# A change to a kernel

A Trainium2 kernel in raw Bass. Each change is traced through the code before it is run; then its result is given, and at the end why.

## The inputs

The reference program's inputs, by name, type and shape:

~~~text
x: float32 [16, 256, 256]
ctx_1024: float32 [16, 120, 256]
L0_attn_W_KQV: float32 [768, 256]
L0_attn_W_O: float32 [256, 256]
L0_xattn_Wq: float32 [256, 256]
L0_xattn_bq: float32 [256]
L0_xattn_Wk: float32 [256, 256]
L0_xattn_bk: float32 [256]
L0_xattn_Wv: float32 [256, 256]
L0_xattn_bv: float32 [256]
L0_xattn_Wo: float32 [256, 256]
L0_xattn_bo: float32 [256]
L0_ffn_Wq: float32 [256, 512]
L0_ffn_bq: float32 [512]
L0_ffn_K1: float32 [64, 32]
L0_ffn_K2: float32 [64, 32]
L0_ffn_W_up: float32 [16384, 256]
L0_ffn_W_down: float32 [16384, 256]
L1_attn_ocr_context: float32 [4, 512, 256]
L1_attn_Wq: float32 [256, 256]
L1_attn_bq: float32 [256]
L1_attn_Wk: float32 [256, 256]
L1_attn_bk: float32 [256]
L1_attn_Wv: float32 [256, 256]
L1_attn_bv: float32 [256]
L1_attn_Wo: float32 [256, 256]
L1_attn_bo: float32 [256]
L1_attn_ocr_bias: float32 [256]
L1_xattn_w_cq: float32 [256]
L1_xattn_b_cq: float32 []
L1_xattn_w_c: float32 [256]
L1_xattn_b_c: float32 []
L1_xattn_w_q: float32 [256]
L1_xattn_b_q: float32 []
L1_xattn_W_l: float32 [256, 1024]
L1_xattn_b_l: float32 [256]
L1_ffn_W1: float32 [8, 256, 1024]
L1_ffn_b1: float32 [8, 1024]
L1_ffn_W2: float32 [8, 1024, 256]
L1_ffn_b2: float32 [8, 256]
L1_ffn_Wr: float32 [256, 8]
L1_ffn_br: float32 [8]
~~~

## The kernel

This version passes the check below. Parts that the changes do not touch are left out, as marked.

~~~python
from contextlib import ExitStack
import concourse.bass as bass
import numpy as np
from concourse import mybir
P = 128
ALU = mybir.AluOpType
ACT = mybir.ActivationFunctionType
AX = mybir.AxisListType
F32 = mybir.dt.float32
BF16 = mybir.dt.bfloat16
U32 = mybir.dt.uint32
I32 = mybir.dt.int32
F16 = mybir.dt.float16
B, S, D = 16, 256, 256
CTX = 120
HEADS, HD = 16, 16
# ... lines 17 to 19 left out
TILES = B * TT
DC = D // P
EPS = 1e-5
def wait(eng, sem, value):
    if isinstance(value, int) and value <= 0:
        return
    eng.wait_ge(sem, value)
class Steps:
    def __init__(self, eng, sem):
        self.eng, self.sem, self.n = eng, sem, 0
    def link(self, instruction):
        self.n += 1
        instruction.then_inc(self.sem, 1)
        self.eng.wait_ge(self.sem, self.n)
# ... lines 34 to 37 left out
class Room:
# ... lines 39 to 45 left out
    def sb(self, name, shape, dt=F32):
        return self.ctx.enter_context(self.nc.sbuf_tensor(f"{self.stage}_{name}", shape, dt))
    def ps(self, name, shape, dt=F32):
        return self.ctx.enter_context(self.nc.psum_tensor(f"{self.stage}_{name}", shape, dt))
    def sem(self, name):
        self.sems.append(self.nc.alloc_semaphore(f"{self.stage}_{name}"))
        return self.sems[-1]
# ... lines 53 to 65 left out
def norm_stage(nc, name, x_all, mean, rstd):
    with ExitStack() as ctx:
# ... lines 68 to 83 left out
        def _(dve):
# ... lines 85 to 97 left out
            steps.link(nc.vector.tensor_tensor(t0[:], guess[:], guess[:], ALU.mult))
            steps.link(nc.vector.tensor_tensor(root[:], t0[:], var[:], ALU.mult))
            steps.link(nc.vector.tensor_scalar(t0[:], root[:], -0.5, 1.5, ALU.mult, ALU.add))
            steps.link(nc.vector.tensor_tensor(rstd[:], guess[:], t0[:], ALU.mult))
def attention_stage(nc, kind, x_all, mean, rstd, ident, d):
    rope = kind == "causal"
    cross = kind == "cross"
    KN = CTX if cross else P
    KT = 1 if cross else TT
# ... lines 107 to 119 stand in the diff
    qcol = {q: sum(seen[i] for i in range(q)) for q in range(TT)}
    COLS = sum(S - qfrom[k] for k in range(KT))
    REACH = 2
    near = {k: (max(0, k * P - REACH), min(S, (k + 1) * P + REACH)) for k in range(KT)}
# ... lines 124 to 131 stand in the diff
        nload = len(w) + 2
        if rope:
            tab = {n: sb(n, [P, S]) for n in ("cosq", "sinq", "cosk", "sink")}
# ... lines 135 to 141 stand in the diff
            bk = sb("bk", [P, DC])
            bv = sb("bv", [P, D])
            bo = sb("bo", [P, D])
            nload += 4
        if kind == "band":
            bias2 = sb("bias2", [P, DC])
            band = sb("band", [P, TT, S])
            nload += 2
        if cross:
            nload += 1
            ctx_sb = sb("ctx", [P, B, D])
            ctx_one = sb("ctx_one", [P, D])
# ... lines 154 to 162 stand in the diff
        nmax = sb("nmax", [P, TT, HEADS])
        nrest = sb("nrest", [CH, S])
        npart = sb("npart", [CH, 2, 3, S], BF16)
        probT = sb("probT", [P, 8, COLS])
        oq = sb("oq", [P, NQUAD, S])
# ... lines 168 to 171 left out
        qscratch = nc.dram_tensor(f"{kind}_qscratch", (2, DC, 6, P, S), BF16).ap()
        kscratch = nc.dram_tensor(f"{kind}_kscratch", (2, DC, 3, P, KS), BF16).ap()
        nscratch = nc.dram_tensor(f"{kind}_nscratch", (2, 2, 3, CH, S), BF16).ap()
        ps_p = ps("ps_p", [P, 2, 512])
# ... lines 176 to 178 left out
        ps_n = ps("ps_n", [P, 512])
        weights = sem("weights")
        ready = sem("ready")
        xn_ready = sem("xn_ready")
        xt_done = sem("xt_done")
# ... lines 184 to 189 stand in the diff
        stacked = [sem(f"stacked{c}") for c in range(DC)]
        v_done = sem("v_done")
        v_used = sem("v_used")
        s1_done = sem("s1_done")
        nmax_ready = sem("nmax_ready")
# ... lines 195 to 205 left out
        spread_done = sem("spread_done")
        on_ready = sem("on_ready")
        y_done = sem("y_done")
        y_used = sem("y_used")
        step = sem("step")
# ... lines 211 to 217 stand in the diff
                if s > 0:
                    e.factor(b, par, s - 1)
                if s == 0:
                    if there(b - 1):
                        e.turn_max(b, par, 1)
# ... lines 223 to 233 left out
                if there(b + 2):
# ... lines 235 to 238 left out
                    if s in PROJECT:
                        e.project(b + 2, par, PROJECT.index(s))
                if s == OUT and there(b - 1):
                    e.out(b - 1)
                if there(b + 1):
                    if s == VALUES:
                        e.values(b + 1, 1 - par)
                    e.find(b + 1, 1 - par, s)
                    if s == CH + 1:
                        e.turn_max(b + 1, 1 - par, 0)
                if s == STACK and there(b + 2):
                    e.stack(b + 2, par, 0)
            e.factor(b, par, HEADS - 1)
            e.end()
        def program(eng, e):
            e.norm(0)
            e.turn(0, 0)
            for j in range(NJ):
# ... lines 257 to 262 left out
            for j in range(NJ):
                e.project(1, 1, j)
            e.stack(1, 1, 0)
            for h in range(HEADS):
                e.find(0, 0, h)
                if h % CH == CH - 1:
                    e.turn_max(0, 0, h // CH)
# ... lines 270 to 296 left out
        def _(sp):
# ... lines 298 to 303 left out
            if rope:
                for n in tab:
                    sp.dma_start(tab[n][:], d[f"{n}"]).then_inc(weights, 16)
# ... lines 307 to 316 left out
                sp.dma_start(band[:], chunks(d["band"])).then_inc(weights, 16)
            def settle(sem, value):
                wait(sp, sem, value)
                sp.wait_ge(weights, 16 * nload)
            class Sync(Part):
# ... lines 322 to 327 stand in the diff
                                         part[:, j, a:a + 1, :].broadcast_to((P, slots, S))).then_inc(parts_out, 16)
                    else:
                        sp.dma_start(kscratch[par, c].rearrange("s p t -> p s t"), part[:, j, :, 0:KS]).then_inc(parts_out, 16)
                def stack(self, b, par, c):
                    settle(parts_out, OUTS * (b + 1))
# ... lines 333 to 338 stand in the diff
                                     by_head(kscratch[par, c, a:a + slots])).then_inc(stacked[c], 16)
                def turn_max(self, b, par, c):
                    settle(n_ready, 2 * b + c + 1)
                    sp.dma_start(nscratch[par, c].rearrange("a h t -> h a t"), npart[:, c, :, :]).then_inc(n_out, 16)
                    settle(n_out, 16 * (2 * b + c + 1))
                    sp.dma_start(qs[ROWS:ROWS + 3, par, c * CH:(c + 1) * CH, :], nscratch[par, c]).then_inc(n_in[c], 16)
            program(sp, Sync())
        @block.tensor
        def _(pe):
            pe.wait_ge(weights, 16 * nload)
            pe.wait_ge(ready, 1)
            def values_before(b):
                return b - 1 if not isinstance(b, int) else min(b, max(1, b - 1))
            class Tensor(Part):
                def turn(self, b, par):
                    pe.wait_ge(xn_ready, b + 1)
                    wait(pe, proj_used, NJ * b)
                    pe.wait_ge(y_used, max(1, b - 2) if isinstance(b, int) else b - 2)
                    for t in range(TT):
                        for c in range(DC):
                            mm = nc.tensor.transpose(ps_p[:, 0, c * S + t * P:c * S + (t + 1) * P],
                                                     xn[:, t, c * P:(c + 1) * P], ident[:])
                    mm.then_inc(xt_done, 1)
                    if cross:
                        wait(pe, v_used, values_before(b))
                        for c in range(DC):
                            mm = nc.tensor.transpose(ps_p[:, 1, c * CTX:(c + 1) * CTX], ctx_one[0:CTX, c * P:(c + 1) * P],
                                                     ident[0:CTX, 0:CTX])
                        mm.then_inc(xt_done, 1)
                def project(self, b, par, j):
                    if j == 0:
                        pe.wait_ge(xt_used, (2 if cross else 1) * (b + 1))
                        wait(pe, v_used, values_before(b))
                    if j >= 2:
# ... lines 373 to 383 stand in the diff
                    if isinstance(b, int) and b in (0, B - 1):
                        pe.wait_ge(proj_used, NJ * (b + 1) - (1 if b == 0 else 0))
                    else:
                        pe.wait_ge(proj_used, NJ * (b + 2) - 1)
                    wait(pe, v_used, b)
                    src = ctxT if cross else xnT
                    for k in range(KT):
                        for c in range(DC):
                            mm = nc.tensor.matmul(ps_p[0:KN, 1, k * D:(k + 1) * D], src[:, par, c, k * KN:(k + 1) * KN],
                                                  w["wv"][:, c, :], start=(c == 0), stop=(c == DC - 1))
                    mm.then_inc(v_done, 1)
                def find(self, b, par, h):
                    if h % CH == 0:
                        pe.wait_ge(stacked[h // CH], STACKED * (b + 1))
                    wait(pe, nmax_ready, HEADS * b + h - 1)
                    for q in range(TT):
                        c0, n = qcol[q], seen[q]
                        mm = nc.tensor.matmul(ps_1[:, h % 2, c0:c0 + n], qs[0:ROWS, par, h, q * P:(q + 1) * P],
                                              ks[0:ROWS, par, h, 0:n], start=True, stop=not rope)
                        if rope:
                            mm = nc.tensor.matmul(ps_1[:, h % 2, c0 + q * P:c0 + (q + 1) * P], ident16[:], mask[:, 0, :],
                                                  start=False, stop=True)
                    mm.then_inc(s1_done, 1)
                def turn_max(self, b, par, c):
                    pe.wait_ge(nmax_ready, HEADS * b + CH * (c + 1))
                    wait(pe, n_ready, 2 * b + c)
                    wait(pe, on_ready, 2 * (b - 1))
                    for t in range(TT):
                        mm = nc.tensor.transpose(ps_n[0:CH, t * P:(t + 1) * P], nmax[:, t, c * CH:(c + 1) * CH], ident[:])
                    mm.then_inc(nt_done, 1)
                def head(self, b, par, h):
                    if h % CH == 0:
                        pe.wait_ge(n_in[h // CH], 16 * (b + 1))
                    wait(pe, p_ready, HEADS * b + h - 1)
                    for k in range(KT):
                        c0, n = kcol[k], S - qfrom[k]
                        mm = nc.tensor.matmul(ps_2[0:KN, h % 2, c0:c0 + n], ks[0:ROWS + 3, par, h, k * KN:(k + 1) * KN],
                                              qs[0:ROWS + 3, par, h, qfrom[k]:S], start=True, stop=not rope)
                        if rope:
# ... lines 423 to 425 left out
                def weigh(self, b, par, j):
                    if j == 0:
                        pe.wait_ge(v_used, b + 1)
                    pe.wait_ge(b_ready if kind == "band" else p_ready, HEADS * b + 4 * j + 4)
# ... lines 430 to 446 left out
                def normalise(self, b):
                    pe.wait_ge(rr_ready, b + 1)
                    for half, bank in enumerate((ps_n, ps_o)):
                        for n in range(2):
                            mm = nc.tensor.matmul(bank[:, n * S:(n + 1) * S], spread[:, 2 * half + n, :], rr[:],
                                                  start=True, stop=True)
                        mm.then_inc(spread_done, 1)
                def out(self, b):
                    pe.wait_ge(on_ready, 2 * (b + 1))
                    pe.wait_ge(proj_used, min(NJ * (b + 4), NJ * B) if isinstance(b, int) else NJ * (b + 4))
                    pe.wait_ge(y_used, b + 1)
                    for t in range(TT):
                        for j in range(NQUAD):
                            mm = nc.tensor.matmul(ps_p[:, 0, t * D:(t + 1) * D], onT[:, j, t * P:(t + 1) * P],
# ... lines 461 to 464 left out
        def _(act):
# ... lines 466 to 468 left out
            class Scalar(Part):
                def turn(self, b, par):
                    act.wait_ge(xt_done, (2 if cross else 1) * b + 1)
                    nc.scalar.activation(xnT[:, par].rearrange("p c s -> p (c s)"), ps_p[:, 0, :], ACT.Copy).then_inc(xt_used, 1)
                    if cross:
                        act.wait_ge(xt_done, 2 * b + 2)
                        nc.scalar.activation(ctxT[:, par].rearrange("p c s -> p (c s)"), ps_p[:, 1, 0:DC * CTX],
# ... lines 476 to 481 stand in the diff
                    wait(act, parts_out, OUTS * b)
                    qk, c = JOBS[j]
                    n = S if qk == 0 else KS
                    for dst in (full[:, j % 2, 0:n], part[:, j, 0, 0:n]):
                        ins = nc.scalar.activation(dst, ps_p[:, (j + 1) % 2, 0:n], ACT.Identity,
                                                   bias=(bq, bk)[qk][:, c:c + 1], scale=(0.25, 1.0)[qk])
                    ins.then_inc(proj_used, 1)
                def values(self, b, par):
                    if not rope:
# ... lines 491 to 493 left out
                    for k in range(KT):
                        ins = nc.scalar.activation(va[:, par, k, :, 0:HD],
                                                   ps_p[:, 1, k * D:(k + 1) * D].rearrange("p (h e) -> p h e", h=HEADS),
                                                   ACT.Copy)
                    ins.then_inc(v_used, 1)
                def head(self, b, par, h):
                    act.wait_ge(s2_done, HEADS * b + h + 1)
                    wait(act, pv_done, NQUAD * b + h // 4 - 1)
                    nc.scalar.activation(probT[0:KN, h % 8, :], ps_2[0:KN, h % 2, 0:COLS], ACT.Exp).then_inc(p_ready, 1)
                def weigh(self, b, par, j):
                    act.wait_ge(pv_done, NQUAD * b + j + 1)
                    if j == 0:
                        wait(act, on_ready, 2 * b)
                    nc.scalar.activation(oq[:, j, :], ps_o[:, 0:S], ACT.Copy).then_inc(oq_ready, 1)
            program(act, Scalar())
        @block.gpsimd
        def _(pool):
# ... lines 511 to 519 stand in the diff
                    pool.wait_ge(rest_ready, NJ * b + j + 1)
                    nc.gpsimd.tensor_tensor(part[:, j, 2, 0:n], rest[:, 0:n], part[:, j, 1, 0:n],
                                            ALU.subtract).then_inc(split_ready, 1)
            program(pool, Pool())
        @block.vector
        def _(dve):
            dve.wait_ge(weights, 16 * nload)
            steps = Steps(dve, step)
            if rope:
                steps.link(nc.vector.tensor_copy(ident16[:], ident[:]))
                steps.link(nc.vector.tensor_copy(mask[:], maskf[:]))
            else:
                if kind == "band":
                    steps.link(nc.vector.tensor_tensor(bq[:], bq[:], bias2[:], ALU.add))
                steps.link(nc.vector.tensor_scalar(bq[:], bq[:], 0.25, None, ALU.mult))
            nc.vector.memset(ks[ROWS:ROWS + 3, :, :, :], 1.0).then_inc(y_used, 1)
# ... lines 536 to 538 left out
            class Vector(Part):
                def norm(self, b):
                    wait(dve, xt_done, (2 if cross else 1) * b)
                    for t in range(TT):
                        ins = nc.vector.tensor_scalar(xn[:, t, :], x_all[:, b * TT + t, :], mean[:, b * TT + t, :],
                                                      rstd[:, b * TT + t, :], ALU.subtract, ALU.mult)
                    if cross:
                        ins = nc.vector.tensor_copy(ctx_one[0:CTX, :], ctx_sb[0:CTX, b, :])
                    ins.then_inc(xn_ready, 1)
                def project(self, b, par, j):
                    if not rope:
# ... lines 550 to 565 stand in the diff
                    dve.wait_ge(v_done, b + 1)
                    wait(dve, pv_done, NQUAD * (b - 1))
                    for k in range(KT):
                        ins = nc.vector.tensor_tensor(
                            va[0:KN, par, k, :, 0:HD],
                            ps_p[0:KN, 1, k * D:(k + 1) * D].rearrange("p (h e) -> p h e", h=HEADS),
                            bv[0:KN, :].rearrange("p (h e) -> p h e", h=HEADS), ALU.add)
                    ins.then_inc(v_used, 1)
                def find(self, b, par, h):
                    dve.wait_ge(s1_done, HEADS * b + h + 1)
                    if rope:
# ... lines 577 to 579 left out
                    else:
                        ins = nc.vector.tensor_reduce(nmax[:, :, h],
                                                      ps_1[:, h % 2, 0:TT * KS].rearrange("p (q k) -> p q k", q=TT),
                                                      AX.X, ALU.max, negate=True)
                    ins.then_inc(nmax_ready, 1)
                def turn_max(self, b, par, c):
# ... lines 586 to 589 left out
                    steps.link(nc.vector.tensor_copy(high, ps_n[0:CH, 0:S]))
                    nc.vector.tensor_tensor(nrest[:], ps_n[0:CH, 0:S], high, ALU.subtract)
                    steps.link(nc.vector.tensor_tensor(middle, ps_n[0:CH, 0:S], high, ALU.subtract))
                    nc.vector.tensor_tensor(low, nrest[:], middle, ALU.subtract).then_inc(n_ready, 1)
                def factor(self, b, par, h):
                    if kind != "band":
                        return
                    dve.wait_ge(p_ready, HEADS * b + h + 1)
                    for k in range(KT):
                        lo, hi = near[k]
                        e = probT[:, h % 8, kcol[k] + lo:kcol[k] + hi]
                        ins = nc.vector.tensor_tensor(e, e, band[:, k, lo:hi], ALU.mult)
# ... lines 602 to 605 left out
                def normalise(self, b):
                    wait(dve, y_done, b)
                    for half, bank in enumerate((ps_n, ps_o)):
                        dve.wait_ge(spread_done, 2 * b + half + 1)
                        nc.vector.tensor_tensor(onT[:, 2 * half:2 * half + 2, :], oq[:, 2 * half:2 * half + 2, :],
                                                bank[:].rearrange("p (j s) -> p j s", j=2), ALU.mult).then_inc(on_ready, 1)
                def out(self, b):
                    dve.wait_ge(y_done, b + 1)
                    wait(dve, y_used, b + 1)
                    for t in range(TT):
                        src = ps_p[:, 0, t * D:(t + 1) * D]
                        if not rope:
                            steps.link(nc.vector.tensor_tensor(ytmp[:, t, :], src, bo[:], ALU.add))
                            src = ytmp[:, t, :]
                        xt = x_all[:, b * TT + t, :]
                        ins = nc.vector.tensor_tensor(xt, src, xt, ALU.add)
# ... lines 622 to 625 left out
NQ = 8
HALF = 32
# ... lines 628 to 642 left out
def peer_stage(nc, x_all, mean, rstd, ident, d):
    with ExitStack() as ctx:
        r = Room(nc, ctx, "peer")
        sb, ps, sem = r.sb, r.ps, r.sem
        SEL = NQ * TOP
        wq = sb("wq", [P, DC, 2 * NQ * HALF])
# ... lines 649 to 678 left out
        rest = sb("rest", [P, 2, P])
# ... lines 680 to 723 left out
        def _(sp):
            sp.dma_start(wq[:], d["peer_wq"].rearrange("(c p) n -> p c n", p=P)).then_inc(loaded, 16)
            for dst, name in ((bq, "peer_bq"), (keys, "peer_keys"), (iota, "iota")):
                sp.dma_start(dst[:], d[name]).then_inc(loaded, 16)
# ... lines 728 to 744 left out
        def _(pe):
# ... lines 746 to 792 left out
            def turn_uvw(t):
                pe.wait_ge(uvw_ready, t + 1)
                pe.wait_ge(q_used, min(t + 2, TILES) if isinstance(t, int) else t + 2)
# ... lines 796 to 830 left out
            def rest():
# ... lines 832 to 834 left out
        def _(act):
            act.wait_ge(loaded, 16 * NLOAD)
            def take_x(t, par):
                act.wait_ge(xt_done, t + 1)
                nc.scalar.activation(xnT[:, par, :, :].rearrange("p c s -> p (c s)"), ps_q[:, 0:DC * P],
                                     ACT.Copy).then_inc(xt_used, 1)
# ... lines 841 to 845 left out
            def take_s(t):
                act.wait_ge(s_done, t + 1)
                wait(act, halves_done, t)
                nc.scalar.activation(s[:].rearrange("p g k -> p (g k)"), ps_s[:].rearrange("p a k -> p (a k)"),
                                     ACT.Copy).then_inc(s_used, 1)
# ... lines 851 to 857 left out
            def take_code(t):
                act.wait_ge(cand_ready, t + 1)
                nc.scalar.activation(code[:].rearrange("p h n j -> p (h n) j"),
                                     cand[:, 1].rearrange("p h n -> p (h n)").unsqueeze(2).broadcast_to((P, NQ * NPAD, 2)),
                                     ACT.Copy).then_inc(code_ready, 1)
            def take_uvw(t, par):
# ... lines 864 to 868 left out
                nc.scalar.activation(wT[0:SEL, :], ps_q[0:SEL, 2 * P:3 * P], ACT.Copy).then_inc(uvw_used, 1)
# ... lines 870 to 933 left out
        def _(dve):
# ... lines 935 to 940 left out
            def norm(t):
                wait(dve, xt_done, t)
                nc.vector.tensor_scalar(xn[:], x_all[:, t, :], mean[:, t, :], rstd[:, t, :], ALU.subtract,
                                        ALU.mult).then_inc(xn_ready, 1)
# ... lines 945 to 956 left out
            def weigh(t, par, n):
# ... lines 958 to 961 left out
                nc.vector.tensor_tensor(gs, ps_w[:, n % 2, :].rearrange("p (k v) -> p v k", v=EV), gs,
                                        ALU.mult).then_inc(gw_ready, 1)
# ... lines 964 to 988 left out
            def candidates(t):
                dve.wait_ge(halves_done, t + 1)
                dst, one, two = (x.rearrange("p k h n -> p (k h) n") for x in (cand[:], ranks[:, 0], ranks[:, 1]))
                rows = 2 * NQ
# ... lines 993 to 1021 left out
            def places(t):
# ... lines 1023 to 1027 left out
                nc.vector.tensor_tensor(ew[:], tv[:, :, 0:TOP], tv[:, :, 0:1].broadcast_to((P, NQ, TOP)),
                                        ALU.subtract).then_inc(exp_in, 1)
            def lookup(t):
# ... lines 1031 to 1034 left out
                rows = eq[:].rearrange("p h k n j -> p (h k) (n j)")
# ... lines 1036 to 1099 left out
            def rest():
# ... lines 1101 to 1103 left out
def bidaf_stage(nc, x_all, mean, rstd, ident, d):
    with ExitStack() as ctx:
# ... lines 1106 to 1271 left out
        def _(act):
# ... lines 1273 to 1275 left out
            def take(z, n, b):
# ... lines 1277 to 1279 left out
                nc.scalar.activation(z.qT[:].rearrange("p c s -> p (c s)"), z.p1[:, 0:DC * CTX], ACT.Copy).then_inc(z.t_used, 1)
# ... lines 1281 to 1290 left out
            def take_prob(z, n, b):
                act.wait_ge(z.pt_done, n + 1)
                nc.scalar.activation(z.probT[0:CTX, :], z.p3[0:CTX, 0:S], ACT.Copy).then_inc(z.pt_used, 1)
            def take_a(z, n, b):
                act.wait_ge(z.a_done, n + 1)
                nc.scalar.activation(z.aT[:].rearrange("p c s -> p (c s)"), z.p0[:], ACT.Copy).then_inc(z.a_used, 1)
            each(act, [take, exps, eexp, take_prob, take_a])
        @block.vector
        def _(dve):
# ... lines 1300 to 1334 left out
            def batch_row(z, n, b):
                dve.wait_ge(z.eexp_ready, n + 1)
                steps.link(nc.vector.reciprocal(z.ei[:], z.es[:]))
                nc.vector.tensor_scalar(z.arow[:], z.erow[:], z.ei[:], None, ALU.mult).then_inc(z.arow_ready, 1)
# ... lines 1339 to 1348 left out
            def product(z, n, b):
                dve.wait_ge(z.a_used, n + 1)
                nc.vector.tensor_tensor(z.caT[:], z.aT[:], z.cT[:], ALU.mult).then_inc(z.ca_ready, 1)
# ... lines 1352 to 1364 left out
TOPE = 2
# ... lines 1366 to 1373 left out
def moe_stage(nc, x_all, mean, rstd, ident, d):
    with ExitStack() as ctx:
        r = Room(nc, ctx, "moe")
        sb, ps, sem = r.sb, r.ps, r.sem
# ... lines 1378 to 1400 left out
        slot = sb("slot", [P, TILES, TOPE], I32)
# ... lines 1402 to 1409 left out
        at = 0
# ... lines 1411 to 1420 left out
        at = 0
        full = view(at, TILES, E)
# ... lines 1423 to 1487 left out
        w1_in = [[sem(f"w1_in{p}{half}") for half in range(2)] for p in range(2)]
# ... lines 1489 to 1512 left out
        def tile_step(e, i, par, forward=(True, True), back=True):
# ... lines 1514 to 1549 left out
        def _(sp):
# ... lines 1551 to 1564 left out
            class Sync(Part):
# ... lines 1566 to 1573 left out
                def stream(self, i, par):
                    ex = sp.value_load(expert[0:1, bass.ds(2 * i + par, 1)], min_val=0, max_val=E - 1)
                    for half in range(2):
                        if not isinstance(i, int) or i > 0:
                            after(h_done, 2 * (2 * i + par - 2) + half + 1)
                        sp.dma_start(w1[:, par, half].unsqueeze(1),
                                     w1_rows[:, bass.ds(ex, 1), :, half * HB * P:(half + 1) * HB * P]).then_inc(w1_in[par][half], 16)
# ... lines 1581 to 1608 left out
        def _(pe):
            pe.wait_ge(loaded, 16 * NLOAD)
            pe.wait_ge(const_ready, 1)
            class Tensor(Part):
# ... lines 1613 to 1641 left out
                def hidden(self, i, par):
                    pe.wait_ge(xgt_used, 2 * i + par + 1)
                    for half in range(2):
                        pe.wait_ge(w1_in[par][half], 16 * (i + 1))
                        wait(pe, bias_ready, 2 * (2 * i + par) + half - 1)
# ... lines 1647 to 1685 left out
        def _(act):
            act.wait_ge(loaded, 16 * NLOAD)
            nc.scalar.activation(es[:, 0, :], ident[:, 0:1], ACT.Exp)
            class Scalar(Part):
# ... lines 1690 to 1695 left out
                def route(self, g):
# ... lines 1697 to 1700 left out
                    nc.scalar.activation(rwT[:], ps_x[0:E, :], ACT.Copy).then_inc(rwt_used, 1)
                def turn(self, i, par):
                    act.wait_ge(xgt_done, 2 * i + par + 1)
                    wait(act, h_done, 2 * (2 * i + par - 1))
                    nc.scalar.activation(xgT[:, par].rearrange("p c q -> p (c q)"), ps_x[:, 0:D], ACT.Copy).then_inc(xgt_used, 1)
                def hidden(self, i, par):
                    for half in range(2):
                        act.wait_ge(bias_ready, 2 * (2 * i + par) + half + 1)
# ... lines 1709 to 1715 left out
        def _(pool):
# ... lines 1717 to 1725 left out
            for q in range(PAIRS):
                wait(pool, sum_ready, q - 1)
                for u in range(2):
                    for k in range(TOPE):
                        nc.gpsimd.indirect_dma_start(pair[:, q % 2, u, k, :], None, y_dram,
                                                     bass.IndirectOffsetOnAxis(slot[:, 2 * q + u, k:k + 1], 0)).then_inc(paired[q % 2], 16)
        @block.vector
        def _(dve):
# ... lines 1734 to 1738 left out
            class Vector(Part):
# ... lines 1740 to 1746 left out
                def route(self, g):
# ... lines 1748 to 1754 left out
                    nc.vector.tensor_tensor(ew[:], top[:, :, 0:TOPE], top[:, :, 0:1].broadcast_to((P, GT, TOPE)),
                                            ALU.subtract).then_inc(exp_in, 1)
# ... lines 1757 to 1780 left out
                def hidden(self, i, par):
                    ex = dve.value_load(expert[0:1, bass.ds(2 * i + par, 1)], min_val=0, max_val=E - 1)
                    wait(dve, y_done, 2 * i + par - 1)
                    for half in range(2):
                        dve.wait_ge(h_done, 2 * (2 * i + par) + half + 1)
                        chunks = slice(half * HB, (half + 1) * HB)
                        nc.vector.tensor_tensor(hT[:, par, chunks, :], ps_h[:, half, :].rearrange("p (m q) -> p m q", m=HB),
                                                b1[:, ex, chunks].unsqueeze(2).broadcast_to((P, HB, P)),
# ... lines 1789 to 1797 left out
            nc.vector.tensor_scalar(steps128, iota[:, 0:MAXT], float(P), None, ALU.mult)
            nc.vector.tensor_tensor(below, iota[:, 0:E].unsqueeze(2).broadcast_to((P, E, E)),
                                    iota[:, 0:E].unsqueeze(1).broadcast_to((P, E, E)), ALU.is_gt)
            steps.link(nc.vector.tensor_copy(total, ps_h[:, 1, 0:E]))
            steps.link(nc.vector.tensor_tensor(above, total.unsqueeze(2).broadcast_to((P, E, MAXT)),
                                               steps128.unsqueeze(1).broadcast_to((P, E, MAXT)), ALU.is_gt))
            steps.link(nc.vector.tensor_reduce(ntile, above, AX.X, ALU.add))
            steps.link(nc.vector.tensor_tensor(prior, ntile.unsqueeze(1).broadcast_to((P, E, E)), below, ALU.mult))
            steps.link(nc.vector.tensor_reduce(first, prior, AX.X, ALU.add))
            steps.link(nc.vector.tensor_scalar(start, first, float(P), None, ALU.mult))
            steps.link(nc.vector.tensor_tensor(full, ps_h[:, 0, 0:TILES * E].rearrange("p (t e) -> p t e", e=E),
                                               start.unsqueeze(1).broadcast_to((P, TILES, E)), ALU.add))
            steps.link(nc.vector.tensor_tensor(picked, hot[:], full.unsqueeze(2).broadcast_to((P, TILES, TOPE, E)), ALU.mult))
            steps.link(nc.vector.tensor_reduce(slotf, picked, AX.X, ALU.add))
            steps.link(nc.vector.tensor_copy(slot[:], slotf))
            nc.vector.tensor_scalar(slot_int[:, 0], slot[:], P.bit_length() - 1, None, ALU.logical_shift_right)
            steps.link(nc.vector.tensor_scalar(slot_int[:, 1], slot[:], P - 1, None, ALU.bitwise_and))
            nc.vector.tensor_copy(tilef, slot_int[:, 0])
            steps.link(nc.vector.tensor_copy(rowf, slot_int[:, 1]))
            def place(t):
                for k in range(TOPE):
                    wait(dve, hot_used, TOPE * t + k - 1)
                    nc.vector.tensor_scalar(rowhot[:, k, :], iota[:], rowf[:, t, k:k + 1], None, ALU.is_equal)
                    nc.vector.tensor_scalar(tilehot[:, k, 0, :], iota[:, 0:JT], tilef[:, t, k:k + 1], iota[:, bass.ds(t, 1)],
                                            ALU.is_equal, ALU.mult)
                    nc.vector.tensor_scalar(tilehot[:, k, 1, :], iota[:, 0:JT], tilef[:, t, k:k + 1], pid[:],
                                            ALU.is_equal, ALU.mult).then_inc(hot_ready, 1)
# ... lines 1825 to 1827 left out
            steps.link(nc.vector.tensor_tensor(passed[0:1], iota[0:1, 0:JT].unsqueeze(2).broadcast_to((1, JT, E)),
                                               first[0:1].unsqueeze(1).broadcast_to((1, JT, E)), ALU.is_ge))
# ... lines 1830 to 1833 left out
            steps.link(nc.vector.scalar_tensor_tensor(tokf, ps_y[:, 0, 0:JT], float(P), tokf, ALU.mult, ALU.add))
# ... lines 1835 to 1838 left out
            def add(i, par):
                dve.wait_ge(xr_in[par], 16 * (i + 1))
                dve.wait_ge(paired[par], 16 * 2 * TOPE * (i + 1))
                for k in range(TOPE):
                    for u in range(2):
                        t = 4 * i + 2 * par + u
                        ins = nc.vector.scalar_tensor_tensor(xr[:, par, u, :], pair[:, par, u, k, :], weight[:, t, k:k + 1],
                                                             xr[:, par, u, :], ALU.mult, ALU.add)
# ... lines 1847 to 1853 left out
def _rows_first(np, wt):
    v = wt.reshape(wt.shape[:-1] + (DC, HEADS // DC, HD))
    return np.swapaxes(v, -1, -2).reshape(wt.shape)
def _slot_rows(np, wt):
    out = np.zeros((HEADS, SLOT, wt.shape[1]), wt.dtype)
    out[:, :HD] = wt.reshape(HEADS, HD, wt.shape[1])
# ... lines 1860 to 1877 stand in the diff
    row, col = np.arange(P)[:, None], np.arange(P)[None, :]
    c["pack"] = (row == col[:, :SLOT] % 4 * SLOT + HD).astype(f)
    c["spread"] = np.stack([row == SLOT * j + col // SLOT for j in range(4)], 1).astype(f)
    c["pid"] = np.arange(P, dtype=f)[:, None]
    c["tri"] = (row < col).astype(f)
    i = np.arange(S)
    near = np.abs(i[:, None] - i[None, :]) <= 2
    c["band"] = np.where(near, f(np.exp(0.1)), f(1.0)).astype(f)
    return c
def _lay_out(np, v):
    a = _constants(np)
# ... lines 1889 to 1896 stand in the diff
              f"{kind}_wv": v[f"{name}_Wv"].T, f"{kind}_wo": _slot_rows(np, v[f"{name}_Wo"].T),
              f"{kind}_bq": _chunk_bias(np, v[f"{name}_bq"]), f"{kind}_bk": _chunk_bias(np, v[f"{name}_bk"]),
              f"{kind}_bv": v[f"{name}_bv"], f"{kind}_bo": v[f"{name}_bo"]}
    a["band_bias"] = _chunk_bias(np, v["L1_attn_ocr_bias"])
    k1, k2 = v["L0_ffn_K1"].T, v["L0_ffn_K2"].T
    keys = np.zeros((4, HALF, 4, KEYS), k1.dtype)
    for n in range(4):
        keys[n, :, n, :] = (k1, k2)[n % 2]
    a |= {"peer_wq": v["L0_ffn_Wq"], "peer_bq": v["L0_ffn_bq"].reshape(4, P).T, "peer_keys": keys.reshape(P, 4 * KEYS),
          "peer_down": v["L0_ffn_W_down"][:EXPERTS].reshape(P, EV, D).transpose(2, 1, 0),
          "peer_up": v["L0_ffn_W_up"][:EXPERTS].reshape(P, EV, D)}
    wl = v["L1_xattn_W_l"].T
    a |= {"bidaf_wl": wl, "bidaf_bl": v["L1_xattn_b_l"],
          "bidaf_vec": np.stack([v["L1_xattn_w_cq"], v["L1_xattn_w_c"], v["L1_xattn_w_q"]]).reshape(3, DC, P).transpose(2, 0, 1),
          "bidaf_b": np.stack([v["L1_xattn_b_cq"], v["L1_xattn_b_c"], v["L1_xattn_b_q"]]).reshape(1, 3)}
    a |= {"moe_w1": v["L1_ffn_W1"], "moe_w2": v["L1_ffn_W2"], "moe_b2": v["L1_ffn_b2"], "moe_wr": v["L1_ffn_Wr"],
          "moe_br": v["L1_ffn_br"], "moe_b1": v["L1_ffn_b1"].reshape(E, HC, P).transpose(2, 0, 1)}
    return {k: np.ascontiguousarray(x) for k, x in a.items()}
def decoder(nc, d):
    with ExitStack() as ctx:
        def sb(name, shape):
            return ctx.enter_context(nc.sbuf_tensor(name, shape, F32))
# ... lines 1919 to 1935 left out
def kernel(**inputs):
    import numpy as np
    import concourse.bacc as bacc
    from concourse.bass_utils import run_bass_kernel_spmd
    arrays = {f"in_{k}": v for k, v in _lay_out(np, {k: np.asarray(v) for k, v in inputs.items()}).items()}
    nc = bacc.Bacc("TRN2", target_bir_lowering=False, num_devices=1)
    d = {k[3:]: nc.dram_tensor(k, v.shape, mybir.dt.from_np(v.dtype), kind="ExternalInput").ap() for k, v in arrays.items()}
# ... lines 1943 to 1945 left out
~~~

## The check

Each version is built for the chip and then run in the instruction-level simulator with its race detector on. The run must end, and the outputs must be finite and agree with the reference within bounds. A version can fail by a data race, a semaphore race, a deadlock, NaN or inf, wrong values, a read of memory that it has not written, or a refusal by the build. The simulator fills memory that was never written with NaN and refuses most reads of bytes that still belong to an earlier tile.

## Change 1, to the kernel above

~~~diff
--- before.py
+++ after.py
@@ -107,13 +107,15 @@
     KS = KT * KN
     NQUAD = HEADS // 4
     CH = HEADS // DC
-    JOBS = [(qk, c) for c in range(DC) for qk in range(2)]
+    JOBS = [(0, None), (1, None)] if rope else [(qk, c) for c in range(DC) for qk in range(2)]
     NJ = len(JOBS)
+    WIDE = DC * S if rope else S
+    HALFD = HD // 2
     QRUNS = [(0, 3, 0), (3, 2, 1), (5, 1, 2)]
     KRUNS = [(0, 3, 0), (3, 2, 0), (5, 1, 0)]
     OUTS = 16 * DC * (len(QRUNS) + 1)
     ROWS = 6 * HD
-    STACKED = 16 * (1 + len(KRUNS))
+    STACKED = 16 * (1 + len(KRUNS)) * (DC if rope else 1)
     qfrom = {k: (k * P if rope else 0) for k in range(KT)}
     kcol = {k: sum(S - qfrom[i] for i in range(k)) for k in range(KT)}
     seen = {q: ((q + 1) * P if rope else KS) for q in range(TT)}
@@ -124,8 +126,7 @@
     with ExitStack() as ctx:
         r = Room(nc, ctx, kind)
         sb, ps, sem = r.sb, r.ps, r.sem
-        names = ["wq", "wqs", "wk", "wks", "wv"] if rope else ["wq", "wk", "wv"]
-        w = {n: sb(n, [P, DC, D]) for n in names}
+        w = {n: sb(n, [P, DC, D]) for n in ("wq", "wk", "wv")}
         w["wo"] = sb("wo", [P, NQUAD, D])
         pack = sb("pack", [P, SLOT])
         spread = sb("spread", [P, NQUAD, P])
@@ -135,7 +136,7 @@
             ident16 = sb("ident16", [P, P], BF16)
             mask = sb("mask", [P, 2, P], BF16)
             maskf = sb("maskf", [P, 2, P])
-            rot = sb("rot", [P, 2, 2, S])
+            rot = sb("rot", [P, 2, 2, DC, S])
             nload += 5
         else:
             bq = sb("bq", [P, DC])
@@ -154,9 +155,9 @@
             ctxT = sb("ctxT", [P, 2, DC, CTX])
         xn = sb("xn", [P, TT, D])
         xnT = sb("xnT", [P, 2, DC, S])
-        full = sb("full", [P, 2, S])
-        rest = sb("rest", [P, S])
-        part = sb("part", [P, NJ, 3, S], BF16)
+        full = sb("full", [P, 2, WIDE])
+        rest = sb("rest", [P, WIDE])
+        part = sb("part", [P, NJ, 3, WIDE], BF16)
         qs = sb("qs", [P, 2, HEADS, S], BF16)
         ks = sb("ks", [P, 2, HEADS, KS], BF16)
         va = sb("va", [P, 2, KT, HEADS, SLOT])
@@ -184,6 +185,7 @@
         xt_used = sem("xt_used")
         proj_done = sem("proj_done")
         proj_used = sem("proj_used")
+        high_ready = sem("high_ready")
         rest_ready = sem("rest_ready")
         split_ready = sem("split_ready")
         parts_out = sem("parts_out")
@@ -211,7 +213,7 @@
         block = ctx.enter_context(nc.Block())
         def there(b):
             return not isinstance(b, int) or 0 <= b < B
-        PROJECT, OUT, VALUES, STACK = (2, 4, 6, 8), 10, 12, 10
+        PROJECT, OUT, VALUES, STACK = (2, 5) if rope else (2, 4, 6, 8), 10, 12, 10
         def macro(e, b, par):
             for s in range(HEADS):
                 e.head(b, par, s)
@@ -322,6 +324,17 @@
                 def project(self, b, par, j):
                     qk, c = JOBS[j]
                     settle(split_ready, NJ * b + j + 1)
+                    if rope:
+                        for e in range(DC):
+                            half = slice(e * S, (e + 1) * S)
+                            if qk == 0:
+                                for slot, slots, a in QRUNS:
+                                    sp.dma_start(qscratch[par, e, slot:slot + slots].rearrange("s p t -> p s t"),
+                                                 part[:, j, a:a + 1, half].broadcast_to((P, slots, S))).then_inc(parts_out, 16)
+                            else:
+                                sp.dma_start(kscratch[par, e].rearrange("s p t -> p s t"),
+                                             part[:, j, :, half]).then_inc(parts_out, 16)
+                        return
                     if qk == 0:
                         for slot, slots, a in QRUNS:
                             sp.dma_start(qscratch[par, c, slot:slot + slots].rearrange("s p t -> p s t"),
@@ -333,6 +346,16 @@
                     def by_head(ap):
                         return ap.rearrange("s (r h) t -> (s r) h t", h=CH)
                     mine = slice(c * CH, (c + 1) * CH)
+                    if rope:
+                        def rows(ap):
+                            return ap.rearrange("s (r h) t -> (s r) h t", h=HEADS)[:, mine, :]
+                        for e in range(DC):
+                            at = e * ROWS // DC
+                            sp.dma_start(qs[at:at + ROWS // DC, par, mine, :], rows(qscratch[par, e])).then_inc(stacked[c], 16)
+                            for slot, slots, a in KRUNS:
+                                sp.dma_start(ks[at + slot * HALFD:at + (slot + slots) * HALFD, par, mine, :],
+                                             rows(kscratch[par, e, a:a + slots])).then_inc(stacked[c], 16)
+                        return
                     sp.dma_start(qs[0:ROWS, par, mine, :], by_head(qscratch[par, c])).then_inc(stacked[c], 16)
                     for slot, slots, a in KRUNS:
                         sp.dma_start(ks[slot * HD:(slot + slots) * HD, par, mine, :],
@@ -373,11 +396,10 @@
                         pe.wait_ge(proj_used, NJ * b + j - 1)
                     qk, chunk = JOBS[j]
                     src, n = (ctxT, CTX) if cross and qk else (xnT, S)
-                    mine = [("wq", "wqs"), ("wk", "wks")] if rope else [("wq",), ("wk",)]
-                    for k, name in enumerate(mine[qk]):
+                    for k, part_of in enumerate(range(DC) if rope else (chunk,)):
                         for c in range(DC):
                             mm = nc.tensor.matmul(ps_p[:, (j + 1) % 2, k * S:k * S + n],
-                                                  w[name][:, c, chunk * P:(chunk + 1) * P], src[:, par, c, :],
+                                                  w[("wq", "wk")[qk]][:, c, part_of * P:(part_of + 1) * P], src[:, par, c, :],
                                                   start=(c == 0), stop=(c == DC - 1))
                     mm.then_inc(proj_done, 1)
                 def values(self, b, par):
@@ -476,6 +498,10 @@
                                              ACT.Copy).then_inc(xt_used, 1)
                 def project(self, b, par, j):
                     if rope:
+                        act.wait_ge(proj_used, NJ * b + j + 1)
+                        wait(act, split_ready, NJ * b + j - 1)
+                        wait(act, parts_out, OUTS * b)
+                        nc.scalar.activation(part[:, j, 0, :], full[:, j % 2, :], ACT.Copy).then_inc(high_ready, 1)
                         return
                     act.wait_ge(proj_done, NJ * b + j + 1)
                     wait(act, split_ready, NJ * b + j - 1)
@@ -511,9 +537,9 @@
             class Pool(Part):
                 def project(self, b, par, j):
                     qk, c = JOBS[j]
-                    n = S if qk == 0 else KS
+                    n = WIDE if qk == 0 or rope else KS
                     src, high = full[:, j % 2, 0:n], part[:, j, 0, 0:n]
-                    pool.wait_ge(proj_used, NJ * b + j + 1)
+                    pool.wait_ge(high_ready if rope else proj_used, NJ * b + j + 1)
                     wait(pool, split_ready, NJ * b + j)
                     nc.gpsimd.tensor_tensor(rest[:, 0:n], src, high, ALU.subtract)
                     nc.gpsimd.tensor_tensor(part[:, j, 1, 0:n], src, high, ALU.subtract).then_inc(rest_ready, 1)
@@ -550,16 +576,16 @@
                         return
                     dve.wait_ge(proj_done, NJ * b + j + 1)
                     qk, c = JOBS[j]
-                    bank = ps_p[:, (j + 1) % 2, :]
+                    bank = ps_p[:, (j + 1) % 2, :].rearrange("p (e t) -> p e t", e=DC)
                     cs, sn = ("cosk", "sink") if qk else ("cosq", "sinq")
                     wait(dve, proj_used, NJ * b + j - 1)
-                    nc.vector.tensor_tensor(rot[:, j % 2, 0, :], bank[:, 0:S], tab[cs][:], ALU.mult)
-                    steps.link(nc.vector.tensor_tensor(rot[:, j % 2, 1, :], bank[:, S:2 * S], tab[sn][:], ALU.mult))
+                    by_cos, by_sin = rot[:, j % 2, 0], rot[:, j % 2, 1]
+                    nc.vector.tensor_tensor(by_cos, bank, tab[cs][:].unsqueeze(1).broadcast_to((P, DC, S)), ALU.mult)
+                    steps.link(nc.vector.tensor_tensor(by_sin, bank, tab[sn][:].unsqueeze(1).broadcast_to((P, DC, S)), ALU.mult))
                     wait(dve, split_ready, NJ * b + j - 1)
-                    wait(dve, parts_out, OUTS * b)
-                    for dst in (full[:, j % 2, :], part[:, j, 0, :]):
-                        ins = nc.vector.tensor_tensor(dst, rot[:, j % 2, 0, :], rot[:, j % 2, 1, :], ALU.add)
-                    ins.then_inc(proj_used, 1)
+                    nc.vector.tensor_tensor(full[:, j % 2, 0:S], by_cos[:, 0, :], by_sin[:, 1, :], ALU.subtract)
+                    nc.vector.tensor_tensor(full[:, j % 2, S:2 * S], by_sin[:, 0, :], by_cos[:, 1, :],
+                                            ALU.add).then_inc(proj_used, 1)
                 def values(self, b, par):
                     if rope:
                         return
@@ -1860,18 +1886,16 @@
     return out.reshape(HEADS * SLOT, wt.shape[1])
 def _chunk_bias(np, b):
     return _rows_first(np, b).reshape(DC, P).T
-def _pairs_swapped(wt):
-    return wt.reshape(wt.shape[0], -1, 2)[:, :, ::-1].reshape(wt.shape)
+def _even_odd(np, wt):
+    v = wt.reshape(wt.shape[0], HEADS, HD // 2, 2)
+    return np.transpose(v, (0, 3, 2, 1)).reshape(wt.shape)
 def _constants(np):
     f = np.float32
     c = {"ident": np.eye(P, dtype=f), "iota": np.tile(np.arange(P, dtype=f), (P, 1))}
     freq = (1.0 / np.power(f(10000.0), np.arange(0, HD, 2, dtype=f) / f(HD))).astype(f)
     angle = np.arange(S, dtype=f)[None, :] * freq[:, None]
     cos, sin = np.cos(angle).astype(f), np.sin(angle).astype(f)
-    ct, st = np.zeros((HD, S), f), np.zeros((HD, S), f)
-    ct[0:HD:2], ct[1:HD:2] = cos, cos
-    st[0:HD:2], st[1:HD:2] = -sin, sin
-    ct, st = np.repeat(ct, HEADS // DC, 0), np.repeat(st, HEADS // DC, 0)
+    ct, st = np.repeat(cos, HEADS, 0), np.repeat(sin, HEADS, 0)
     c |= {"cosk": ct, "sink": st, "cosq": ct * f(0.25), "sinq": st * f(0.25)}
     far = np.full((P, P), -1e30, f)
     c["mask"] = np.concatenate([np.triu(far, 1), np.tril(far, -1)])
@@ -1889,8 +1913,7 @@
     a["x"] = v["x"]
     a["ctx"] = v["ctx_1024"]
     wk, wq, wv = (m.T for m in np.split(v["L0_attn_W_KQV"], 3, axis=0))
-    a |= {"causal_wq": _rows_first(np, wq), "causal_wk": _rows_first(np, wk), "causal_wv": wv,
-          "causal_wqs": _rows_first(np, _pairs_swapped(wq)), "causal_wks": _rows_first(np, _pairs_swapped(wk)),
+    a |= {"causal_wq": _even_odd(np, wq), "causal_wk": _even_odd(np, wk), "causal_wv": wv,
           "causal_wo": _slot_rows(np, v["L0_attn_W_O"].T)}
     for kind, name in (("cross", "L0_xattn"), ("band", "L1_attn")):
         a |= {f"{kind}_wq": _rows_first(np, v[f"{name}_Wq"].T), f"{kind}_wk": _rows_first(np, v[f"{name}_Wk"].T),
~~~

### Trace

1. The hunks, in order.
- Constants: for rope `JOBS` has two jobs (NJ = 2), `WIDE` = 512, `HALFD` = 8, `STACKED` = 16·4·2 = 128. `OUTS` stays 16·2·4 = 128.
- `wqs`, `wks` dropped from `w`.
- `rot` becomes [P, 2, 2, DC, S].
- `full`, `rest`, `part` take width `WIDE`.
- New semaphore `high_ready`.
- `PROJECT` line rewritten with `OUT, VALUES, STACK`.
- Sync `project`, rope: `part` halves to `qscratch`, `kscratch`, on `parts_out`.
- Sync `stack`, rope: scratch to `qs`, `ks`, on `stacked[c]`.
- Tensor `project`: both weight chunks into bank `(j + 1) % 2` of `ps_p`.
- Scalar `project`, rope: copy of `full` into `part[:, j, 0, :]`, increments `high_ready`.
- Pool `project`: width, and a wait on `high_ready`.
- Vector `project`: new rotation; the `parts_out` wait and the write of `part` removed.
- Host: `_even_odd`, new tables, new weights.

2. Does the `PROJECT` line unpack? It parses as `((2, 5) if rope else (2, 4, 6, 8)), 10, 12, 10`: four values. Two slots match NJ = 2.

3. Load count. `nload = len(w) + 2` drops by 2 with `w`. The loads of `w` are in lines 298 to 303, left out.

4. Non-rope kinds. `WIDE` = S, `STACKED` is 64, the matmul loop runs over `(chunk,)` with k = 0, and `n` in Pool is as before. Their instructions are unchanged.

5. Tensor `project`. j = 0 uses bank 1, j = 1 bank 0. k = 0, 1 write columns 0:256 and 256:512, each a closed group over c = 0, 1. The Trainium skill, "PSUM — Partial Sum Buffer", says a starting matmul clears written-bits over the bank but leaves data. The first group is complete before the second starts, so both halves are right.

6. Bank waits with NJ = 2. `if j >= 2` never fires, so only the j == 0 waits remain.
- Bank 0, `project(b, 1)`: earlier readers are the scalar copy of `xnT` (covered by `xt_used`) and vector `project(b-1, 1)` (covered in `turn` by `proj_used >= 2b`). `turn` also waits `y_used >= b - 2`. `y_used` starts with the memset's increment, and `out(x)` appears to bring it to x + 2 (line 622 is left out). `turn(b+2)` in macro b needs b, which is `out(b-2)`, issued at s = 10 of macro b-1. Covered.
- `out(b-1)` in macro b waits `proj_used >= 2(b+3)`, all projects through batch b+2; capped at 32 for integer b. It is met at s = 5.
- Bank 1, `project(b, 0)`: waits `v_used >= values_before(b)`. For b = 5 that is 4, `values(3)`, issued at s = 12 of macro 2. Covered. Vector `project(b-1, 0)` is covered by `turn`.
- `values(b)` waits `proj_used >= 2(b+2) - 1`: job 0 of batch b+1 is done, the last reader of bank 1. For b = 0 it waits 1, job 0 of batch 0. For b = 15 it waits 32. With NJ = 2 the last job on bank 1 is j = 0, count 2b' + 1, which agrees.

7. Vector `project`. `by_cos`, `by_sin` are [P, 2, 256]; `bank` is the single PSUM input. `steps.link` on the second multiply waits before the two reads. The first multiply carries no increment, but it sits ahead of the linked one on the same FIFO queue. Rewriting `rot[:, j % 2]` waits `proj_used >= 2b + j - 1`: for b = 3, j = 1 that is 6, job 1 of batch 2, the last reader. The two writes of `full` hit disjoint columns.

8. Overwrite of `full[:, j]`. It waits `split_ready >= 2b + j - 1`, Pool's job j of batch b-1. Does that also cover the new scalar reader? Pool waited `high_ready >= 2(b-1) + j + 1` before that increment, and `high_ready` fires on the scalar copy's completion. Ordered through the chain.

9. Removed `wait(dve, parts_out, OUTS * b)`. It guarded `part[:, j, 0]`; the write and the wait both moved to the scalar engine. Pool's writes of slots 1 and 2 follow `high_ready`, so they too come after `parts_out >= 128b`. Count per batch: q 2·3 DMAs, k 2 DMAs, 8·16 = 128 = `OUTS`. Can a later DMA fill that count early? The DMAs of batch b need `split_ready` of batch b, which lies behind this wait, so only batches below b contribute. `stack` waits 128(b+1) on the issuing queue with nothing further issued.

10. Scalar copy. SBUF fp32 [128, 512] to bf16, legal. It reads `full` after `proj_used >= 2b + j + 1`, incremented on the second `full` write, with the first ahead of it in the queue. Does it block the queue into a cycle? At s = 2 the scalar engine waits on vector `project`, which needs `proj_done`, from tensor `project`. That needs `xt_used` (scalar `turn`; its call in lines 235 to 238 is left out, above the project call) and `v_used` from the previous macro. None needs scalar work after s = 2. `parts_out >= 128(b+2)` was raised in macro b-1.

11. Sync `project` shapes. `part[:, j, a:a+1, half]` broadcast to (128, slots, 256) fills `qscratch[par, e, slot:slot+slots]`. `part[:, j, :, half]` is [128, 3, 256] against `kscratch[par, e]` with KS = 256. All six and three slots are written for e = 0, 1, bf16 to bf16.

12. `stack`. `rows` splits p = r·16 + h, r < 8. `(s r)` merges, since the s stride 128·256 equals 8·(16·256). q gives 48 rows at `at` = 0, 48. k runs land at at+0:24, at+24:40, at+40:48 with 3, 2, 1 slots of 8 rows. All 96 rows are written. Count: 2·(1+3)·16 = 128 = `STACKED`. Slot pairing per half: q is 0,0,0,1,1,2 and k is 0,1,2,0,1,0, with the same r order.

13. Both chunks. `stack(·, ·, 0)` now reads both jobs, all covered by `settle(parts_out, OUTS * (b + 1))`. The call for c = 1 is in lines left out. Scratch reuse under the same `par`: the new writes follow tensor `project(b+2)`, which is behind `find(b)` and its `stacked` waits for both c.

14. Values. `_even_odd` maps column h·16 + 2i + e to e·128 + i·16 + h. `np.repeat(cos, HEADS, 0)` gives partition p the frequency p // 16 = i. Old form: even row x0·cos − x1·sin, odd row x1·cos + x0·sin. New: `by_cos[:, 0] - by_sin[:, 1]` and `by_sin[:, 0] + by_cos[:, 1]`. Equal, with the 0.25 still in the q tables.

15. Space, per partition. Weights −4 KiB, `rot` +4, `full` +2, `rest` +1, `part` 6 KiB before and after. Net +3 KiB; the total cannot be formed.

16. Weighing. No printed line gives a race, a miscount or a wrong index. The riskiest new access is the scalar read of `full` against the next vector overwrite, closed by `wait(dve, split_ready, NJ * b + j - 1)` together with Pool's wait on `high_ready`. The remaining doubt lies in the loop tail and the load lines left out. The forecast is a pass.

Verdict before the run: it passes the check (chance of passing: 77 in 100).

### Result

The version failed with a semaphore race.

~~~text
SemaphoreRace: SP (I-291) increments semaphore 111:causal_stacked0 from 128 to 144 and is not ordered after PE (I-606)'s wait for it >= 128, which can be met by SP (I-260) (incremented it to 32), SP (I-261) (incremented it to 48), SP (I-262) (incremented it to 64), SP (I-263) (incremented it to 80), SP (I-264) (incremented it to 96), SP (I-265) (incremented it to 112), SP (I-266) (incremented it to 128) and also by SP (I-261) (incremented it to 48), SP (I-262) (incremented it to 64), SP (I-263) (incremented it to 80), SP (I-264) (incremented it to 96), SP (I-265) (incremented it to 112), SP (I-266) (incremented it to 128) and this update: on hardware the wait may pass after either.
~~~

## Trying a fix

PE's `find(0, 0, 0)` waits for `causal_stacked0` at 128, the eight DMAs of `stack(0, 0, 0)`. I-291 is the first DMA of `stack(1, 1, 0)`; with it counted, the wait may pass without I-260, the first `KRUNS` DMA. Every engine reaches `stack(1, 1, 0)` before that `find`, so I-291 cannot follow the wait; it must follow the counted increments. SP settles only `parts_out` there. Step 12 checks the total, not this order. The change cut the copies from 96, 48, 32 and 16 rows, all multiples of 16, to 48, 24, 16 and 8; 24 or 8 rows use fewer than 16 engines, which likely lost the old order. SP has to await batch b-1's full count before issuing batch b. Placed in `stack`, that covers both semaphores and every batch.

~~~diff
--- before.py
+++ after.py
@@ -348,4 +348,5 @@
                     mine = slice(c * CH, (c + 1) * CH)
                     if rope:
+                        settle(stacked[c], STACKED * b)
                         def rows(ap):
                             return ap.rearrange("s (r h) t -> (s r) h t", h=HEADS)[:, mine, :]
~~~

SP now issues batch b's increments only after all `STACKED * b` earlier ones of `stacked[c]` have arrived, so PE's wait cannot be filled by a later batch. The awaited DMAs are already issued on SP and need nothing further, so no cycle arises; batch 0 skips the count. No memory is added. The risk left is a second fault hidden behind this one, in the earlier `PROJECT` slots or the left-out loop lines; a pass remains more likely. Chance of passing: 77 in 100.

The patched version passed the check.

The run confirms that ordering batch b's DMAs behind batch b-1's full count clears the report; the patched version was not run on a chip, and the share of the 24- and 8-row copies was not tested alone. The calls of `stack` for batch 0 and for `c = 1` are in lines left out, so the argument that the awaited DMAs are already issued on SP rests partly on lines that are not shown. "I-291 cannot follow the wait" is false: SP and PE run separate streams, so SP could wait for a `find` result.

## Why change 1 failed

For a wait for at least a count, an uncounted increment is safe when ordered after the wait or after the counted increments; this one was neither. The passing kernel had the same printed call order; there the increments were likely kept in order by copies on all 16 engines.

Chip harm is unsettled: the Trainium skill, "DMA: Bandwidth & Descriptors", warns against in-flight DMAs sharing a semaphore, yet the `parts_out` DMAs in between may cover batch 0.

The trace in hindsight. Step 12 closed `stacked` on a total: "Count: 2·(1+3)·16 = 128 = `STACKED`." The sum is right, but the step assumed that only batch 0 could supply it. Step 9 asked "Can a later DMA fill that count early?" of `parts_out` alone, and no step asked it of `stacked[c]`.

No step ran the prologue for this semaphore, although the printed `program` shows `e.stack(1, 1, 0)` above the `e.find(0, 0, h)` loop. Step 12 also listed runs of 24, 16 and 8 rows without noting that 24 and 8 change the engine count.

Step 13's chain for scratch reuse runs through the same `stacked` waits of `find(b)`, so without this order it did not prove the reuse safe. Step 16's "No printed line gives a race" is false.

To carry over. When a change touches what increments a semaphore counted across batches, check for each wait for at least a count that every increment it does not count is ordered after the wait or after the increments that it counts. Run the prologue separately, because its call order can differ from the steady loop.
